# A change to a kernel

A Trainium2 kernel in raw Bass. Each change is traced through the code before it is run; then its result is given, and at the end why.

## The inputs

From the reference program:

~~~python
kernel_name = 'mk_macaron_d1_jaxref_r4_af1aa5'
~~~

The reference program's inputs, by name, type and shape:

~~~text
L0_attn_x: float32 [16, 1024, 256]
L0_attn_norm_w: float32 [256]
L0_attn_w_in: float32 [256, 1024]
L0_attn_conv_w: float32 [512, 1, 4]
L0_attn_conv_b: float32 [512]
L0_attn_w_x: float32 [512, 48]
L0_attn_w_dt: float32 [16, 512]
L0_attn_b_dt: float32 [512]
L0_attn_A_log: float32 [512, 16]
L0_attn_D: float32 [512]
L0_attn_w_out: float32 [512, 256]
L0_ffn_w_gate: float32 [704, 256]
L0_ffn_w_up: float32 [704, 256]
L0_ffn_w_down: float32 [256, 704]
~~~

## The kernel

This version passes the check below. Parts that the changes do not touch are left out, as marked.

~~~python
import concourse.bass as bass
# ... lines 2 to 8 stand in the diff
AX = mybir.AxisListType
P = 128
SEQS, L, D = 16, 1024, 256
DI, NS, TAPS = 512, 16, 4
RANK = 16
# ... lines 14 to 19 stand in the diff
NT = L // P
KD = D // P
ND = DI // P
FK = -(-FF // P)
HALF = 512
LN_EPS = 1e-5
RMS_EPS = 2.0 ** -23
TO_STEP = float(2 ** 22)
# ... lines 28 to 34 stand in the diff
    return ap.unsqueeze(2).to_broadcast([rows, n, BLK])
def macaron_kernel(nc, x, norm_w, w_in, conv_w, conv_b, w_x, w_dt, b_dt, a_log, d_skip, w_out,
                   w_gate, w_up, w_down, out):
    ctx = ExitStack()
    with ctx:
        sb = lambda name, shape, dt=F32: ctx.enter_context(nc.sbuf_tensor(name, shape, dt))
# ... lines 41 to 47 left out
        delta = sb("delta", [P, ND, L])
        du = sb("du", [P, ND, L])
        decay = sb("decay", [P, ND, L])
# ... lines 51 to 73 stand in the diff
        cb = sb("cb", [P, ND])
        dsk = sb("dsk", [P, ND])
# ... lines 76 to 86 left out
        XB, HB = D // BLK, FF // BLK
        x_scale, xr = sb("x_scale", [P, 2, XB]), sb("x_inv", [P, XB])
        xa = sb("x_absmax", [P, XB])
        h_scale, hr = sb("h_scale", [P, 2, HB]), sb("h_inv", [P, HB])
        ha = sb("h_absmax", [P, HB])
        ps = ctx.enter_context(nc.psum_tensor("ps", [P, 8 * HALF], F32))
# ... lines 93 to 104 stand in the diff
        S = {n: sem(n) for n in names}
        def clear_semaphores():
# ... lines 107 to 128 left out
        V, A, G, T = nc.vector, nc.scalar, nc.gpsimd, nc.tensor
        def grid_ops(src, dst, mag, absmax, scale, inv, rows, n):
            r = slice(0, rows)
            return [
                lambda: V.tensor_reduce(absmax[r], blocks(src), AX.X, ALU.max, apply_absolute_value=True),
                lambda: V.tensor_scalar(inv[r], absmax[r], SIXTH_UP, TINY, ALU.mult, ALU.max),
                lambda: V.reciprocal(inv[r], inv[r]),
                lambda: V.tensor_scalar(scale[r], absmax[r], SIXTH, TINY, ALU.mult, ALU.max),
                lambda: V.tensor_tensor(blocks(dst), blocks(src), spread(inv[r], rows, n), ALU.mult),
                lambda: V.tensor_scalar(mag.bitcast(I32), dst.bitcast(I32), 0x7F800000, 0x00400000,
                                        ALU.bitwise_and, ALU.bitwise_or),
                lambda: V.tensor_scalar(mag, mag, 1.5, TO_STEP, ALU.max, ALU.mult),
                lambda: V.tensor_tensor(dst, dst, mag, ALU.add),
                lambda: V.tensor_tensor(dst, dst, mag, ALU.subtract),
                lambda: V.tensor_tensor(blocks(dst), blocks(dst), spread(scale[r], rows, n), ALU.mult),
            ]
        n_full = FF // P
        rest = FF - n_full * P
# ... lines 147 to 159 left out
        with nc.Block() as block:
            @block.sync
            def _(sp):
# ... lines 163 to 178 left out
                load(nw[:, :], norm_w.rearrange("(c p) -> p c", p=P), allow_slow_non_contiguous=True)
                load(x_in[:, :, :], x[0].rearrange("(t p) d -> p t d", p=P))
# ... lines 181 to 199 stand in the diff
                A.activation(a_neg[:, :, :], a_neg[:, :, :], ACT.Exp).then_inc(S["prep_a"], 1)
            @block.vector
            def _(v):
                done = 0
                def link(ins):
                    nonlocal done
                    done += 1
# ... lines 207 to 220 stand in the diff
                turns = 0
                for raw, rows, dsts, factor in tiles_w:
# ... lines 223 to 226 left out
                    for k, dst in enumerate(dsts):
# ... lines 228 to 230 left out
                        link(V.tensor_scalar(dst, bank(k % 8)[0:kk, 0:rows], factor, None, ALU.mult))
            @block.tensor
# ... lines 233 to 239 stand in the diff
                    for k, dst in enumerate(dsts):
                        kk = dst.shape[0]
                        T.transpose(bank(k % 8)[0:kk, 0:rows], raw[:, k * P:k * P + kk],
                                    ident[0:rows, 0:rows]).then_inc(S["prep_t"], 1)
# ... lines 244 to 248 left out
        PAIR = [bank(4, 2), bank(6, 2)]
# ... lines 250 to 253 left out
        dt_pair = lambda d: PAIR[(d + 1) % 2]
        def half(buffer, e):
# ... lines 256 to 261 stand in the diff
            s = x[b] if isinstance(b, int) else x[bass.ds(b, 1)].rearrange("o l d -> (o l) d")
            return s.rearrange("(t p) d -> p t d", p=P)
        def out_rows(b, tt):
# ... lines 265 to 275 stand in the diff
            n = len(tiles)
            steps = []
            of = lambda i, name, *args, cost=0: steps.append((cost, name, i, *args)) if 0 <= i < n else None
            def x_all(i):
                if i < n and (i == 0 or tiles[i][0] != tiles[i - 1][0]):
                    steps.append((3500, "stats", tiles[i][0]))
                for k, c in enumerate(X_COST):
                    of(i, "x_step", k, cost=c)
            x_all(0)
# ... lines 285 to 312 stand in the diff
            add = lambda name, *args, room=0: steps.append((room, name, *args))
            add("stats", MIX, room=ROOM["stats"])
            for k in range(NT):
# ... lines 316 to 322 left out
            for d in range(ND):
# ... lines 324 to 326 left out
                for j in range(1, TAPS):
                    add("tap", d, j, room=ROOM["tap"])
# ... lines 329 to 380 stand in the diff
                add("gate_z", e, room=ROOM["gate_z"])
                if e + 2 < ND + 2:
                    add("project_z", e + 2)
# ... lines 384 to 397 left out
        def merged(long, short, share):
            whole = sum(c for c, *_ in long) * share
            part = sum(c for c, *_ in short) or 1
            order, at, done, gone = [step[1:] for step in short[:LEAD]], LEAD, 0, 0
            for step in long:
                order.append(step[1:])
                gone += step[0]
                while at < len(short) and done * whole <= gone * part:
                    order.append(short[at][1:])
# ... lines 407 to 421 stand in the diff
                    parts[name](*args)
        def turn(mix, tiles, load_next, store_of):
            n_tiles = len(tiles)
            order = merged(mixer_steps(), ffn_steps(tiles), SHARE) if mix else [q[1:] for q in ffn_steps(tiles)]
            place = {g: k for k, g in enumerate(q[1] for q in order if q[0] == "stats")}
            src_of = {MIX: x_mid, **FFN_SRC}
            n_store = sum(1 for which, _ in tiles if which == FFN2)
# ... lines 429 to 438 stand in the diff
                        sp.wait_ge(S["loaded"], 16)
                    if n_store:
                        sp.wait_ge(S["stored"], 16 * n_store)
                @block.gpsimd
                def _(g):
                    def stats(grp):
# ... lines 445 to 462 left out
                    def delta_u(d):
                        g.wait_ge(S["delta_done"], d + 1)
                        G.tensor_tensor(du[:, d, :], delta[:, d, :], u[:, d, :], ALU.mult).then_inc(S["du_done"], 1)
                    def feed(n, d):
                        if n == 0:
                            g.wait_ge(S["du_done"], d + 1)
                        elif n == 1:
# ... lines 470 to 477 stand in the diff
                            g.wait_ge(S["sp_step"], 2 * d + 1)
                            G.tensor_tensor(drive[:, d, :], du[:, d, :], drive[:, d, :], ALU.subtract)\
# ... lines 480 to 485 left out
                    def accumulate(n, k):
                        if k in SIDE:
                            at = len(SIDE) * n + SIDE.index(k)
                            g.wait_ge(S["side_read"], at + 1)
                            if n:
                                g.wait_ge(*sums(n - 1, k))
                            else:
                                g.wait_ge(S["y_init"], NT)
                            G.tensor_tensor(y[:, k, :], y[:, k, :], side[:, :], ALU.add).then_inc(S["side_sum"], 1)
                    def x_step(i, k):
                        xq, xm = xq2[:, i % 2, :], xm2[:, i % 2, :]
                        if k == 8:
                            g.wait_ge(S["x_magic_done"], i + 1)
                            G.tensor_tensor(xq, xq, xm, ALU.add).then_inc(S["x_round"], 1)
                        elif k == 9:
                            g.wait_ge(S["x_round"], 2 * i + 1)
                            G.tensor_tensor(xq, xq, xm, ALU.subtract).then_inc(S["x_round"], 1)
                        elif k == 10:
                            g.wait_ge(S["x_round"], 2 * i + 2)
# ... lines 505 to 511 stand in the diff
                            if k > H_HAND:
                                g.wait_ge(S["h_round"], (11 - H_HAND) * i + k - H_HAND)
                            G.tensor_tensor(hq, hq, mag, ALU.add if k == 9 else ALU.subtract).then_inc(S["h_round"], 1)
                        elif k == 11:
                            if H_HAND < 11:
                                g.wait_ge(S["h_round"], (11 - H_HAND) * (i + 1))
# ... lines 518 to 523 left out
                def _(a):
# ... lines 525 to 536 left out
                    def tap0(d):
                        a.wait_ge(S["xs_ps"], d + 1)
                        A.activation(drive[:, d, :], PAIR[d % 2], ACT.Identity, bias=cb[:, d:d + 1],
                                     scale=cw[:, d, TAPS - 1:TAPS]).then_inc(S["tap0_done"], 1)
                    def tanh_u(d):
                        a.wait_ge(S["conv_done"], d + 1)
# ... lines 543 to 551 stand in the diff
                            .then_inc(S["c_sb"], 1)
                    def shift_dt(d):
                        a.wait_ge(S["dt_done"], d + 1)
# ... lines 555 to 578 stand in the diff
                        else:
                            a.wait_ge(S["scan_done"], ND * (n - 1) + d + 1)
# ... lines 581 to 593 stand in the diff
                    def x_turn(i):
                        a.wait_ge(S["xqT_ps"], i + 1)
                        A.activation(xqT[:, :, :].rearrange("p c t -> p (c t)"), b3[:, 0:KD * P], ACT.Copy)\
                            .then_inc(S["xqT_sb"], 1)
                    def gate_up(i, k):
# ... lines 599 to 603 left out
                    def h_turn(i):
                        a.wait_ge(S["hqT_ps"], 2 * i + 1)
                        A.activation(hqT[:, 0:4, :].rearrange("p c t -> p (c t)"), b3, ACT.Copy)\
                            .then_inc(S["hqT_sb"], 1)
                    def h_turn_rest(i):
                        a.wait_ge(S["hqT_ps"], 2 * i + 2)
                        A.activation(hqT[:, 4, :], b3[:, 0:P], ACT.Copy)
                        A.activation(hqT[0:FF - 5 * P, 5, :], b3[0:FF - 5 * P, P:2 * P], ACT.Copy)\
# ... lines 612 to 618 stand in the diff
                @block.tensor
                def _(t):
                    def turn_in(c):
                        t.wait_ge(S["xn_done"], NT)
                        for k in range(NT):
                            last = T.transpose(PAIR[c][:, k * P:(k + 1) * P], xn[:, k, c * P:(c + 1) * P], ident[:, :])
                        last.then_inc(S["xnT_ps"], 1)
                    def project_in(d):
# ... lines 627 to 629 left out
                        for k in range(2):
                            for c in range(KD):
                                last = T.matmul(PAIR[d % 2][:, k * HALF:(k + 1) * HALF], win[:, c, d * P:(d + 1) * P],
                                                xnT[:, c, k * HALF:(k + 1) * HALF],
                                                start=(c == 0), stop=(c == KD - 1))
                        last.then_inc(S["xs_ps"], 1)
                    def project_x():
                        t.wait_ge(S["conv_done"], ND - 1)
# ... lines 638 to 644 stand in the diff
                    def turn_c():
                        t.wait_ge(S["xd_sb"], 1)
                        t.wait_ge(S["conv_done"], ND)
                        for k in range(NT):
                            last = T.transpose(PAIR[1][:, k * 2 * NS:(k + 1) * 2 * NS],
                                               bsb[0:2 * NS, 0, k * P:(k + 1) * P], ident[0:2 * NS, 0:2 * NS])
# ... lines 651 to 660 stand in the diff
                            last = T.matmul(dt_pair(d)[:, k * HALF:(k + 1) * HALF],
                                            wdt[ROW_DT:ROW_DT + RANK, d * P:(d + 1) * P],
                                            bsb[ROW_DT:ROW_DT + RANK, 0, k * HALF:(k + 1) * HALF],
                                            start=True, stop=True)
# ... lines 665 to 688 stand in the diff
                        else:
                            t.wait_ge(S["y_init"], NT)
                        for d in range(ND):
                            if k == 0:
                                t.wait_ge(S["scan_done"], ND * n + d + 1)
# ... lines 694 to 703 stand in the diff
                            t.wait_ge(S["late_done"], e - ND - 1)
                        for c in range(KD):
                            last = T.matmul(bank(4 + e % 2), win[:, c, DI + d * P:DI + (d + 1) * P],
                                            xnT[:, c, k * HALF:(k + 1) * HALF],
                                            start=(c == 0), stop=(c == KD - 1))
                        last.then_inc(S["z_ps"], 1)
# ... lines 710 to 716 stand in the diff
                            last = T.transpose(bank(6 + e % 2)[:, j * P:(j + 1) * P],
                                               y[:, k * NT // 2 + j, d * P:(d + 1) * P], ident[:, :])
                        last.then_inc(S["yT_ps"], 1)
                    def project_out(k2):
                        t.wait_ge(S["f_done"], ND if k2 < 2 else 2 * ND)
                        t.wait_ge(S["z_done"], ND + 1 + k2)
                        for k in (2 * k2, 2 * k2 + 1):
                            for d in range(ND):
                                last = T.matmul(bank(4 + k2 % 2)[:, (k % 2) * D:(k % 2 + 1) * D],
                                                du[:, d, k * P:(k + 1) * P], wout[:, d, :],
                                                start=(d == 0), stop=(d == ND - 1))
# ... lines 728 to 735 stand in the diff
                    def gate_up(i, k):
                        t.wait_ge(S["xqT_sb"], i + 1)
                        if i:
                            t.wait_ge(S["h_done"], i)
                        lo, hi = GU_EDGES[k:k + 2]
                        for c in range(KD):
                            last = T.matmul(gu_ps[:, lo:hi], xqT[:, c, :], wgu[:, c, lo:hi],
                                            start=(c == 0), stop=(c == KD - 1))
                        if k == 3:
# ... lines 745 to 751 stand in the diff
                        for c in range(4):
                            last = T.transpose(b3[:, c * P:(c + 1) * P], hq[:, c * P:(c + 1) * P], ident[:, :])
                        last.then_inc(S["hqT_ps"], 1)
                    def h_turn_rest(i):
                        t.wait_ge(S["hqT_sb"], 2 * i + 1)
# ... lines 757 to 760 left out
                    def down(i, k):
                        if k == 0:
                            t.wait_ge(S["hqT_sb"], 2 * i + 2)
                            t.wait_ge(S["xqT_sb"], min(i + 3, n_tiles))
                        kk = min(P, FF - k * P)
                        ins = T.matmul(b3[:, D:2 * D], hqT[0:kk, k, :], wd[0:kk, k, :],
                                       start=(k == 0), stop=(k == FK - 1))
# ... lines 768 to 774 stand in the diff
                def _(v):
                    counts = {}
                    def chain(name, ins):
                        counts[name] = counts.get(name, 0) + 1
                        ins.then_inc(S[name], 1)
                        return counts[name]
# ... lines 781 to 794 left out
                    def tap(d, j):
# ... lines 796 to 805 left out
                        else:
                            ins.then_inc(S["conv_done"], 1)
                    def act_u(d):
# ... lines 809 to 835 stand in the diff
                                        ALU.add, ALU.add).then_inc(S["dt_done"], 1)
                    def softplus(d, k):
                        if k == 0:
                            v.wait_ge(S["e_done"], d + 1)
# ... lines 840 to 844 left out
                    def scan(n, d):
                        v.wait_ge(S["decay_done"], ND * n + d + 1)
                        v.wait_ge(S["drive_done"], ND * n + d + 1)
# ... lines 848 to 854 stand in the diff
                            v.wait_ge(*sums(n - 1, k))
                        V.scalar_tensor_tensor(y[:, k, :], bank(6 + k % 2), csb[:, k, NS + n:NS + n + 1],
                                               y[:, k, :], ALU.mult, ALU.add).then_inc(S["y_acc"], 1)
# ... lines 858 to 873 left out
                    def x_step(i, k):
# ... lines 875 to 884 left out
                        elif k <= 7:
                            v.wait_ge(S["xq_step"], counts["xq_step"])
                            ins = grid_ops(xq, xq, xm, xa, x_scale[:, i % 2, :], xr, P, XB)[k - 1]()
                            if k == 7:
                                ins.then_inc(S["x_magic_done"], 1)
# ... lines 890 to 907 stand in the diff
                            else:
                                v.wait_ge(S["h_step"], counts["h_step"])
                            if k == 5 and i >= 2:
# ... lines 911 to 917 stand in the diff
                                chain("h_step", ins)
                    def ffn_out(i):
                        grp, tt = tiles[i]
                        v.wait_ge(S["down_ps"], i + 1)
                        if mix and grp == FFN1:
                            v.wait_ge(S["resid_done"], 2)
# ... lines 924 to 930 stand in the diff
            clear_semaphores()
        tiles_of = lambda which: [(which, k) for k in range(NT)]
# ... lines 933 to 942 left out
def kernel(**inputs):
# ... lines 944 to 948 left out
    for name in _INS:
        a = np.ascontiguousarray(inputs[name])
        arrays[f"in_{name}"] = a
        args.append(nc.dram_tensor(f"in_{name}", a.shape, mybir.dt.from_np(a.dtype), kind="ExternalInput").ap())
    args.append(nc.dram_tensor("out_0", (SEQS, L, D), F32, kind="ExternalOutput").ap())
# ... lines 954 to 956 left out
~~~

## The check

Each version is built for the chip and then run in the instruction-level simulator with its race detector on. The run must end, and the outputs must be finite and agree with the reference within bounds. A version can fail by a data race, a semaphore race, a deadlock, NaN or inf, wrong values, a read of memory that it has not written, or a refusal by the build. The simulator fills memory that was never written with NaN and refuses most reads of bytes that still belong to an earlier tile. The race detector takes semaphore waits and drains, with what follows from them, as order. Queue order serves between TensorE's matmuls and transposes, except in the row-tile case below; on another engine it does not order a compute instruction's write after an earlier compute instruction's read, whatever the distance. It also counts as data races, when nothing orders them, two engines on one PSUM bank and 32-partition quadrant, reads included; two matmuls from different row tiles of one tiling mode into one bank and quadrant; and two Pool instructions in which different Q7 cores both read or both write the same 16 partitions, the cores being counted from each operand's start partition. A wait on an engine's compute instruction covers its earlier compute instructions. Most reads of SBUF or PSUM bytes last written under another tensor's name are refused, padding included.

## Change 1, to the kernel above

~~~diff
--- before.py
+++ after.py
@@ -2,7 +2,6 @@
 from concourse import mybir
 from contextlib import ExitStack
 F32 = mybir.dt.float32
-BF16 = mybir.dt.bfloat16
 I32 = mybir.dt.int32
 ALU = mybir.AluOpType
 ACT = mybir.ActivationFunctionType
@@ -14,6 +13,7 @@
 FF = 704
 BLK = 16
 SHARE = 0.92
+KEPT = (1, 5)
 H_HAND = 11
 LEAD = 12
 SIDE = (3,)
@@ -28,7 +28,8 @@
 SIXTH = 1.0 / 6.0
 SIXTH_UP = (1.0 / 6.0) * (1.0 + 2.0 ** -22)
 TINY = 1e-12
-ROW_B, ROW_C, ROW_DT = 0, NS, 96
+ROW_B, ROW_C, ROW_DT = 0, NS, 2 * NS
+ROWS = 3 * NS
 def blocks(ap):
     return ap.rearrange("p (a b) -> p a b", b=BLK)
 def spread(ap, rows, n):
@@ -51,23 +52,23 @@
         drive = sb("drive", [P, ND, L])
         h = sb("h", [P, ND, L])
         bsb = sb("bsb", [P, 2, L])
-        b_parts = sb("b_parts", [96, L], BF16)
+        b_rows = nc.dram_tensor("b_rows", (NS, L), F32, kind="Internal").ap()
         csb = sb("csb", [P, NT, 2 * NS])
         xq2 = sb("xq2", [P, 2, D])
         xm2 = sb("xm2", [P, 2, D])
         th = sb("th", [P, FF])
         hq2 = sb("hq2", [P, 2, FF])
-        hm = sb("hm", [P, FF])
+        hm2 = sb("hm2", [P, 2, FF])
         side = sb("side", [P, DI])
+        kept = sb("kept", [P, len(KEPT), DI])
         xqT = sb("xqT", [P, KD, P])
         hqT = sb("hqT", [P, FK, P])
         wgu = sb("wgu", [P, KD, 2 * FF])
         wd = sb("wd", [P, FK, D])
         win = sb("win", [P, KD, 2 * DI])
-        wx = sb("wx", [P, ND, P])
+        wx = sb("wx", [P, ND, ROWS])
         wdt = sb("wdt", [P, DI])
         wout = sb("wout", [P, ND, D])
-        sel = sb("sel", [96, NS, P], BF16)
         ident = sb("ident", [P, P])
         a_neg = sb("a_neg", [P, ND, NS])
         cw = sb("cw", [P, ND, TAPS])
@@ -93,12 +94,11 @@
         bank = lambda k, n=1: ps[:, k * HALF:(k + n) * HALF]
         gu_ps = ps[:, 0:2 * FF]
         b3 = bank(3)
-        b_ps = bank(4, 2)
         names = """loaded stored prep_v prep_p prep_a prep_t
             stats_done rstd_done xl_done sq_done rr_done xn_done resid_done xnT_ps xnT_sb xs_ps
-            tap0_done conv_done tanh_u_done u_done xd_ps xd_sb split_step split_done cT_ps c_sb dt_ps
+            tap0_done conv_done tanh_u_done u_done xd_ps xd_sb b_out b_in_even b_in_odd kept_read kept_sum kept_out cT_ps c_sb dt_ps
             dt_done e_step e_done ln_done sp_step sp_rest delta_done du_done ud_done udT_ps y_init
-            b_bc_ps b_sb decay_done drive_done scan_done hT_ps y_acc side_read side_sum
+            decay_done drive_done scan_done hT_ps y_acc side_read side_sum
             tap_step xq_step x_magic_done x_round xq_done xqT_ps xqT_sb gu_done tanh_g_done h_done h_step
             q_done h_round hq_done hqT_ps hqT_sb down_ps ffn_done
             z_ps yT_ps tanh_z_done z_done f_done o_ps late_done stat_step""".split()
@@ -181,19 +181,13 @@
                 sp.wait_ge(S["loaded"], 16 * n_loads[0])
             @block.gpsimd
             def _(g):
-                G.memset(ident[:, :], 0.0)
                 G.memset(m_half[:, :], -0.5)
                 G.memset(wd[:, :, :], 0.0)
                 G.memset(hqT[:, :, :], 0.0)
-                G.memset(sel[:, :, :], 0.0).then_inc(S["prep_p"], 1)
+                G.memset(ident[:, :], 0.0).then_inc(S["prep_p"], 1)
                 g.wait_ge(S["prep_p"], 1)
                 G.affine_select(out=ident[:, :], in_=ident[:, :], compare_op=ALU.not_equal, fill=1.0,
                                 base=0, pattern=[[-1, P]], channel_multiplier=1).then_inc(S["prep_p"], 1)
-                for k in range(3):
-                    G.affine_select(out=sel[:, :, :], in_=sel[:, :, :], compare_op=ALU.not_equal, fill=1.0,
-                                    base=-32 * k, pattern=[[-1, NS], [0, P]],
-                                    channel_multiplier=1).then_inc(S["prep_p"], 1)
-                    g.wait_ge(S["prep_p"], 3 + k)
             @block.scalar
             def _(a):
                 a.wait_ge(S["loaded"], 16 * n_loads[0])
@@ -207,14 +201,12 @@
                     ins.then_inc(S["prep_v"], 1)
                     v.wait_ge(S["prep_v"], done)
                 v.wait_ge(S["loaded"], 16 * n_loads[0])
-                v.wait_ge(S["prep_p"], 5)
+                v.wait_ge(S["prep_p"], 2)
                 link(V.tensor_scalar(cw[:, :, :], cw[:, :, :], 0.5, None, ALU.mult))
                 link(V.tensor_scalar(cb[:, :], cb[:, :], 0.5, None, ALU.mult))
                 link(V.tensor_scalar(win[:, :, DI:2 * DI], win[:, :, DI:2 * DI], 0.5, None, ALU.mult))
                 wxr = drive[:, 1, 0:ND * 3 * NS].rearrange("p (c n) -> p c n", c=ND)
-                link(V.memset(wx[:, :, :], 0.0))
-                for k in range(3):
-                    link(V.tensor_copy(wx[:, :, 32 * k:32 * k + 2 * NS], wxr[:, :, RANK:RANK + 2 * NS]))
+                link(V.tensor_copy(wx[:, :, ROW_B:ROW_B + 2 * NS], wxr[:, :, RANK:RANK + 2 * NS]))
                 link(V.tensor_copy(wx[:, :, ROW_DT:ROW_DT + RANK], wxr[:, :, 0:RANK]))
                 v.wait_ge(S["prep_a"], 1)
                 link(V.tensor_scalar(a_neg[:, :, :], a_neg[:, :, :], -1.0, None, ALU.mult))
@@ -233,7 +225,7 @@
             def _(t):
                 t.wait_ge(S["prep_p"], 2)
                 t.wait_ge(S["loaded"], 16 * n_loads[0])
-                at = 3 + 1 + 3 + 1 + 1
+                at = 3 + 2 + 1
                 for raw, rows, dsts, factor in tiles_w:
                     at += 10
                     t.wait_ge(S["prep_v"], at)
@@ -256,6 +248,10 @@
             return buffer[:, e % ND, (e // ND) * HALF:(e // ND + 1) * HALF]
         def state(n):
             return (drive, h)[n % 2]
+        def b_of(n):
+            return bsb[:, (n + 1) % 2, :]
+        def b_in(n):
+            return S["b_in_odd" if n % 2 else "b_in_even"], 16 * (n // 2 + 1)
         def wide(d):
             return y[:, 2 * d:2 * d + 2, :].rearrange("p a b -> p (a b)")
         def seq_rows(b):
@@ -265,11 +261,10 @@
             s = out[b] if isinstance(b, int) else out[bass.ds(b, 1)].rearrange("o l d -> (o l) d")
             return s[tt * P:(tt + 1) * P, :]
         X_COST = [200, 335, 80, 170, 80, 335, 200, 200, 0, 0, 0]
-        GU_COST, DOWN_COST = 1200, 430
         H_COST = [800, 800, 800, 90, 350, 90, 800, 430, 430, 800, 800, 0]
-        ROOM = dict(stats=0, layer_norm=0, tap=0, act_u=0, split=0, shift_dt=0, gated=0, late=0, scan_0=2000,
+        ROOM = dict(gate_up=1200, down=430, stats=0, layer_norm=0, tap=0, act_u=0, shift_dt=0, gated=0, late=0, skip_start=0, scan_0=2000,
                     rms_norm=7000, turn_in=928, first_in=6000, project_in=5460, tanh_u=1110, project_x=12000,
-                    project_dt=4200, log=4000, softplus=1819, sum_start=595, first_feed=3000, scan=2000, state=1388,
+                    project_dt=4200, log=1000, softplus=1819, sum_start=595, first_feed=3000, scan=2000, state=1388,
                     accumulate=420, gate_z=2000, project_out=1500)
         GU_EDGES = [0, HALF, FF, 2 * HALF, 2 * FF]
         def ffn_steps(tiles):
@@ -285,28 +280,28 @@
             of(0, "x_turn")
             x_all(1)
             for k in range(4):
-                of(0, "gate_up", k, cost=GU_COST)
+                of(0, "gate_up", k, cost=ROOM["gate_up"])
             for i in range(n + 2):
                 of(i, "h_step", 0, cost=H_COST[0])
                 of(i - 2, "ffn_out", cost=340)
+                of(i + 1, "x_turn")
                 of(i, "h_step", 1, cost=H_COST[1])
+                for k in range(4):
+                    of(i + 1, "gate_up", k, cost=ROOM["gate_up"])
+                    of(i, "h_step", 2 + k, cost=H_COST[2 + k])
                 of(i - 1, "h_turn")
-                of(i, "h_step", 2, cost=H_COST[2])
-                of(i, "h_step", 3, cost=H_COST[3])
-                of(i - 1, "h_turn_rest")
-                of(i, "h_step", 4, cost=H_COST[4])
-                of(i, "h_step", 5, cost=H_COST[5])
-                of(i + 1, "x_turn")
                 of(i, "h_step", 6, cost=H_COST[6])
                 of(i, "h_step", 7, cost=H_COST[7])
-                for k in range(4):
-                    of(i + 1, "gate_up", k, cost=GU_COST)
-                    of(i, "h_step", 8 + k, cost=H_COST[8 + k])
-                for k in range(2):
-                    of(i - 1, "down", k, cost=DOWN_COST)
+                of(i - 1, "h_turn_rest")
+                of(i, "h_step", 8, cost=H_COST[8])
+                of(i, "h_step", 9, cost=H_COST[9])
+                for k in range(3):
+                    of(i - 1, "down", k, cost=ROOM["down"])
+                of(i, "h_step", 10, cost=H_COST[10])
+                of(i, "h_step", 11, cost=H_COST[11])
                 x_all(i + 2)
-                for k in range(2, FK):
-                    of(i - 1, "down", k, cost=DOWN_COST)
+                for k in range(3, FK):
+                    of(i - 1, "down", k, cost=ROOM["down"])
             return steps
         def mixer_steps():
             steps = []
@@ -329,52 +324,54 @@
                 add("tanh_u", d, room=ROOM["tanh_u"])
                 add("act_u", d, room=ROOM["act_u"])
             add("project_x", room=ROOM["project_x"])
-            for k in range(6):
-                add("split", k, room=ROOM["split"])
+            add("b_fetch", 0)
             add("turn_c")
             add("project_dt", 0, room=ROOM["project_dt"])
             for d in range(ND):
                 if d + 1 < ND:
                     add("project_dt", d + 1, room=ROOM["project_dt"])
                 add("shift_dt", d, room=ROOM["shift_dt"])
-            add("log", room=ROOM["log"])
+            add("b_fetch", 1)
             for d in range(ND):
-                add("skip_start", d)
+                add("log", d, room=ROOM["log"])
             for d in range(ND):
                 for k in range(4):
                     add("softplus", d, k, room=ROOM["softplus"])
                 add("delta_u", d)
+                add("skip_start", d, room=ROOM["skip_start"])
             for k in range(NT):
                 add("sum_start", k, room=ROOM["sum_start"])
-            for n in range(2):
-                add("spread_b", n)
+                if k - 2 in KEPT:
+                    add("keep", -1, k - 2)
             for n in range(2):
                 for d in range(ND):
                     if n == 0:
                         add("decay", 0, d)
                     add("feed", n, d, room=ROOM["first_feed"] if n == 0 else 0)
             for n in range(NS + 1):
-                if 2 <= n + 1 < NS:
-                    add("spread_b", n + 1)
                 for d in range(ND):
                     if n < NS:
                         add("scan", n, d, room=ROOM["scan" if n else "scan_0"])
                     if n + 1 < NS:
                         add("decay", n + 1, d)
-                    if n == NS and d == 0:
-                        add("project_z", 0)
-                        add("project_z", 1)
                     if n:
                         for k in (2 * d, 2 * d + 1):
                             add("accumulate", n - 1, k, room=ROOM["accumulate"])
                             if k + 2 < NT:
                                 add("turn_h", n - 1, k + 2)
+                            if k - 2 in KEPT:
+                                add("keep", n - 1, k - 2)
                 if 2 <= n + 1 < NS:
                     for d in range(ND):
                         add("feed", n + 1, d)
+                if 2 <= n + 2 < NS:
+                    add("b_fetch", n + 2)
                 if n < NS:
                     add("turn_h", n, 0)
                     add("turn_h", n, 1, room=ROOM["state"])
+            add("keep_out")
+            add("project_z", 0)
+            add("project_z", 1)
             add("turn_y", 0)
             add("turn_y", 1)
             for e in range(2 * ND):
@@ -407,15 +404,18 @@
                     done += short[at][0]
                     at += 1
             return order + [step[1:] for step in short[at:]]
+        by_vector = [k for k in range(NT) if k not in SIDE + KEPT]
         def sums(n, k, before=False):
+            if k in KEPT:
+                return S["kept_read"], len(KEPT) * n + KEPT.index(k) + 1
             if k in SIDE:
                 return S["side_read" if before else "side_sum"], len(SIDE) * n + SIDE.index(k) + 1
-            rest = [q for q in range(NT) if q not in SIDE]
-            return S["y_acc"], len(rest) * n + rest.index(k) + 1
-        def all_sums(wait, n):
-            wait(S["y_acc"], (NT - len(SIDE)) * (n + 1))
+            return S["y_acc"], len(by_vector) * n + by_vector.index(k) + 1
+        def all_sums(wait):
+            wait(S["y_acc"], len(by_vector) * NS)
             if SIDE:
-                wait(S["side_sum"], len(SIDE) * (n + 1))
+                wait(S["side_sum"], len(SIDE) * NS)
+            wait(S["kept_out"], len(KEPT))
         def take(order, parts):
             for name, *args in order:
                 if name in parts:
@@ -429,10 +429,23 @@
             with nc.Block() as block:
                 @block.sync
                 def _(sp):
-                    for i, (which, tt) in enumerate(tiles):
+                    def ffn_out(i):
+                        which, tt = tiles[i]
                         if which == FFN2:
                             sp.wait_ge(S["ffn_done"], i + 1)
                             sp.dma_start(out_rows(store_of, tt), x_late[:, tt, :]).then_inc(S["stored"], 16)
+                    def b_fetch(n):
+                        if n == 0:
+                            sp.wait_ge(S["xd_sb"], 1)
+                            sp.dma_start(b_rows, bsb[ROW_B:ROW_B + NS, 0, :]).then_inc(S["b_out"], 16)
+                            sp.wait_ge(S["b_out"], 16)
+                        elif n == 1:
+                            sp.wait_ge(S["c_sb"], 1)
+                            sp.wait_ge(S["dt_ps"], ND)
+                        else:
+                            sp.wait_ge(S["drive_done"], ND * (n - 1))
+                        sp.dma_start(b_of(n), b_rows[n].partition_broadcast(P)).then_inc(b_in(n)[0], 16)
+                    take(order, dict(ffn_out=ffn_out, b_fetch=b_fetch))
                     if load_next is not None:
                         sp.wait_ge(S["ffn_done"], n_tiles)
                         sp.dma_start(x_in[:, :, :], seq_rows(load_next)).then_inc(S["loaded"], 16)
@@ -470,8 +483,8 @@
                             g.wait_ge(S["udT_ps"], NT)
                         else:
                             g.wait_ge(S["hT_ps"], NT * (n - 1))
-                        g.wait_ge(S["b_sb"], n + 1)
-                        G.tensor_tensor(state(n)[:, d, :], du[:, d, :], bsb[:, n % 2, :], ALU.mult)\
+                        g.wait_ge(*b_in(n))
+                        G.tensor_tensor(state(n)[:, d, :], du[:, d, :], b_of(n), ALU.mult)\
                             .then_inc(S["drive_done"], 1)
                     def softplus(d, k):
                         if k == 2:
@@ -505,7 +518,7 @@
                             G.tensor_tensor(blocks(xq), blocks(xq), spread(x_scale[:, i % 2, :], P, XB), ALU.mult)\
                                 .then_inc(S["xq_done"], 1)
                     def h_step(i, k):
-                        hq, mag = hq2[:, i % 2, :], hm[:, :]
+                        hq, mag = hq2[:, i % 2, :], hm2[:, i % 2, :]
                         if k == H_HAND:
                             g.wait_ge(S["q_done"], i + 1)
                         if H_HAND <= k < 11:
@@ -543,9 +556,7 @@
                         A.activation(wide(d), drive[:, d, :], ACT.Tanh).then_inc(S["tanh_u_done"], 1)
                     def project_x():
                         a.wait_ge(S["xd_ps"], 1)
-                        A.activation(bsb[0:2 * NS, 0, :], PAIR[0][0:2 * NS, :], ACT.Copy).then_inc(S["xd_sb"], 1)
-                        A.activation(bsb[ROW_DT:ROW_DT + RANK, 0, :], PAIR[0][ROW_DT:ROW_DT + RANK, :], ACT.Copy)\
-                            .then_inc(S["xd_sb"], 1)
+                        A.activation(bsb[0:ROWS, 0, :], PAIR[0][0:ROWS, :], ACT.Copy).then_inc(S["xd_sb"], 1)
                     def turn_c():
                         a.wait_ge(S["cT_ps"], 1)
                         A.activation(csb[:, :, :].rearrange("p t n -> p (t n)"), PAIR[1][:, 0:NT * 2 * NS], ACT.Copy)\
@@ -555,24 +566,17 @@
                         A.activation(du[:, d, :], delta[:, d, :], ACT.Abs).then_inc(S["e_step"], 1)
                         a.wait_ge(S["e_step"], d + 1)
                         A.activation(du[:, d, :], du[:, d, :], ACT.Exp, scale=-1.0).then_inc(S["e_done"], 1)
-                    def log():
-                        for d in range(ND):
-                            a.wait_ge(S["e_done"], d + 1)
-                            if d == 0:
-                                a.wait_ge(S["split_done"], 1)
-                            A.activation(wide(d), du[:, d, :], ACT.Ln, bias=1.0).then_inc(S["ln_done"], 1)
+                    def log(d):
+                        a.wait_ge(S["e_done"], d + 1)
+                        A.activation(wide(d), du[:, d, :], ACT.Ln, bias=1.0).then_inc(S["ln_done"], 1)
                     def skip_start(d):
                         a.wait_ge(S["resid_done"], 2)
                         A.activation(h[:, d, :], u[:, d, :], ACT.Copy, scale=dsk[:, d:d + 1]).then_inc(S["ud_done"], 1)
                     def sum_start(k):
                         a.wait_ge(S["delta_done"], ND)
                         a.wait_ge(S["udT_ps"], k + 1)
-                        A.activation(y[:, k, :], bank(6 + k % 2), ACT.Copy).then_inc(S["y_init"], 1)
-                    def spread_b(n):
-                        a.wait_ge(S["b_bc_ps"], n + 1)
-                        if n >= 2:
-                            a.wait_ge(S["drive_done"], ND * (n - 1))
-                        A.activation(bsb[:, n % 2, :], b_ps, ACT.Copy).then_inc(S["b_sb"], 1)
+                        to = kept[:, KEPT.index(k), :] if k in KEPT else y[:, k, :]
+                        A.activation(to, bank(6 + k % 2), ACT.Copy).then_inc(S["y_init"], 1)
                     def decay_of(n, d):
                         if n == 0:
                             a.wait_ge(S["du_done"], d + 1)
@@ -581,13 +585,23 @@
                         A.activation(decay[:, d, :], delta[:, d, :], ACT.Exp, scale=a_neg[:, d, n:n + 1])\
                             .then_inc(S["decay_done"], 1)
                     def accumulate(n, k):
-                        if k in SIDE:
+                        if k in KEPT:
+                            j = KEPT.index(k)
+                            a.wait_ge(S["hT_ps"], NT * n + k + 1)
+                            a.wait_ge(S["kept_sum"], len(KEPT) * n + j + 1)
+                            A.activation(kept[:, j, :], bank(6 + k % 2), ACT.Copy, scale=csb[:, k, NS + n:NS + n + 1])\
+                                .then_inc(S["kept_read"], 1)
+                        elif k in SIDE:
                             at = len(SIDE) * n + SIDE.index(k)
                             a.wait_ge(S["hT_ps"], NT * n + k + 1)
                             if at:
                                 a.wait_ge(S["side_sum"], at)
                             A.activation(side[:, :], bank(6 + k % 2), ACT.Copy, scale=csb[:, k, NS + n:NS + n + 1])\
                                 .then_inc(S["side_read"], 1)
+                    def keep_out():
+                        a.wait_ge(S["kept_sum"], len(KEPT) * (NS + 1))
+                        for j, k in enumerate(KEPT):
+                            A.activation(y[:, k, :], bank(4 + j), ACT.Copy).then_inc(S["kept_out"], 1)
                     def project_z(e):
                         a.wait_ge(S["z_ps"], e + 1)
                         A.activation(half(delta, e), bank(4 + e % 2), ACT.Tanh).then_inc(S["tanh_z_done"], 1)
@@ -612,7 +626,7 @@
                             .then_inc(S["hqT_sb"], 1)
                     take(order, dict(layer_norm=layer_norm, rms_norm=rms_norm, turn_in=turn_in, tap0=tap0,
                                      tanh_u=tanh_u, project_x=project_x, turn_c=turn_c, shift_dt=shift_dt,
-                                     log=log, skip_start=skip_start, sum_start=sum_start, spread_b=spread_b,
+                                     log=log, skip_start=skip_start, sum_start=sum_start, keep_out=keep_out,
                                      decay=decay_of, project_z=project_z, x_turn=x_turn, gate_up=gate_up,
                                      accumulate=accumulate,
                                      h_turn=h_turn, h_turn_rest=h_turn_rest))
@@ -638,7 +652,7 @@
                         for d in range(ND):
                             t.wait_ge(S["u_done"], d + 1)
                             for k in range(2):
-                                last = T.matmul(PAIR[0][:, k * HALF:(k + 1) * HALF], wx[:, d, :],
+                                last = T.matmul(PAIR[0][0:ROWS, k * HALF:(k + 1) * HALF], wx[:, d, :],
                                                 u[:, d, k * HALF:(k + 1) * HALF],
                                                 start=(d == 0), stop=(d == ND - 1))
                         last.then_inc(S["xd_ps"], 1)
@@ -651,10 +665,8 @@
                         last.then_inc(S["cT_ps"], 1)
                     def project_dt(d):
                         if d == 0:
-                            t.wait_ge(S["xd_sb"], 2)
+                            t.wait_ge(S["xd_sb"], 1)
                             t.wait_ge(S["c_sb"], 1)
-                        elif d == 1:
-                            t.wait_ge(S["split_step"], 2)
                         else:
                             t.wait_ge(S["dt_done"], d - 1)
                         for k in range(2):
@@ -665,24 +677,13 @@
                         last.then_inc(S["dt_ps"], 1)
                     def sum_start(k):
                         t.wait_ge(S["ud_done"], ND)
-                        if k < 2:
-                            t.wait_ge(S["dt_done"], ND)
-                        else:
+                        t.wait_ge(S["dt_done"], ND)
+                        if k >= 2:
                             t.wait_ge(S["y_init"], k - 1)
                         for d in range(ND):
                             last = T.transpose(bank(6 + k % 2)[:, d * P:(d + 1) * P],
                                                h[:, d, k * P:(k + 1) * P], ident[:, :])
                         last.then_inc(S["udT_ps"], 1)
-                    def spread_b(n):
-                        if n == 0:
-                            t.wait_ge(S["split_done"], 1)
-                            t.wait_ge(S["dt_done"], ND)
-                        else:
-                            t.wait_ge(S["b_sb"], n)
-                        for k in range(2):
-                            last = T.matmul(b_ps[:, k * HALF:(k + 1) * HALF], sel[:, n, :],
-                                            b_parts[:, k * HALF:(k + 1) * HALF], start=True, stop=True)
-                        last.then_inc(S["b_bc_ps"], 1)
                     def turn_h(n, k):
                         if n or k >= 2:
                             t.wait_ge(*sums(n if k >= 2 else n - 1, (k - 2) % NT, before=True))
@@ -694,10 +695,18 @@
                             last = T.transpose(bank(6 + k % 2)[:, d * P:(d + 1) * P],
                                                state(n)[:, d, k * P:(k + 1) * P], ident[:, :])
                         last.then_inc(S["hT_ps"], 1)
+                    def keep(n, k):
+                        j = KEPT.index(k)
+                        if n < 0:
+                            t.wait_ge(S["y_init"], k + 1)
+                        else:
+                            t.wait_ge(S["kept_read"], len(KEPT) * n + j + 1)
+                        T.matmul(bank(4 + j), ident[:, :], kept[:, j, :], start=(n < 0), stop=(n == NS - 1))\
+                            .then_inc(S["kept_sum"], 1)
                     def project_z(e):
                         d, k = e % ND, e // ND
                         if e < 2:
-                            t.wait_ge(S["b_sb"], NS)
+                            t.wait_ge(S["kept_out"], len(KEPT))
                         elif e < ND + 2:
                             t.wait_ge(S["z_done"], e - 1)
                         else:
@@ -710,7 +719,7 @@
                     def turn_y(e):
                         d, k = e % ND, e // ND
                         if e < 2:
-                            all_sums(t.wait_ge, NS - 1)
+                            all_sums(t.wait_ge)
                         else:
                             t.wait_ge(S["f_done"], e - 1)
                         for j in range(NT // 2):
@@ -728,8 +737,8 @@
                         last.then_inc(S["o_ps"], 1)
                     def x_turn(i):
                         t.wait_ge(S["xq_done"], i + 1)
-                        if i >= 2:
-                            t.wait_ge(S["hqT_sb"], 2 * (i - 1))
+                        if i >= 3:
+                            t.wait_ge(S["ffn_done"], i - 2)
                         for c in range(KD):
                             last = T.transpose(b3[:, c * P:(c + 1) * P], xq2[:, i % 2, c * P:(c + 1) * P], ident[:, :])
                         last.then_inc(S["xqT_ps"], 1)
@@ -745,7 +754,7 @@
                             last.then_inc(S["gu_done"], 1)
                     def h_turn(i):
                         t.wait_ge(S["hq_done"], i + 1)
-                        t.wait_ge(S["xqT_sb"], min(i + 2, n_tiles))
+                        t.wait_ge(S["xqT_sb"], min(i + 3, n_tiles))
                         if i:
                             t.wait_ge(S["ffn_done"], i)
                         hq = hq2[:, i % 2, :]
@@ -768,7 +777,7 @@
                         if k == FK - 1:
                             ins.then_inc(S["down_ps"], 1)
                     take(order, dict(turn_in=turn_in, project_in=project_in, project_x=project_x, turn_c=turn_c,
-                                     project_dt=project_dt, sum_start=sum_start, spread_b=spread_b, turn_h=turn_h,
+                                     project_dt=project_dt, sum_start=sum_start, turn_h=turn_h, keep=keep,
                                      project_z=project_z, turn_y=turn_y, project_out=project_out, x_turn=x_turn,
                                      gate_up=gate_up, h_turn=h_turn, h_turn_rest=h_turn_rest, down=down))
                 @block.vector
@@ -809,27 +818,6 @@
                         v.wait_ge(S["tanh_u_done"], d + 1)
                         V.scalar_tensor_tensor(u[:, d, :], wide(d), 1.0, drive[:, d, :], ALU.add, ALU.mult)\
                             .then_inc(S["u_done"], 1)
-                    def split(k):
-                        xd, r = PAIR[0], bsb[:, 1, :]
-                        mid = wide(0)[:, 0:L // 2].bitcast(BF16)
-                        if k == 0:
-                            v.wait_ge(S["u_done"], ND)
-                            v.wait_ge(S["xd_sb"], 2)
-                        else:
-                            v.wait_ge(S["split_step"], k)
-                        if k == 0:
-                            ins = V.tensor_copy(b_parts[:, :], xd[0:96, :])
-                        elif k == 1:
-                            ins = V.tensor_tensor(r[0:96, :], xd[0:96, :], b_parts[:, :], ALU.subtract)
-                        elif k == 2:
-                            ins = V.tensor_copy(mid[0:96, :], r[0:96, :])
-                        elif k == 3:
-                            ins = V.tensor_copy(b_parts[32:64, :], mid[32:64, :])
-                        elif k == 4:
-                            ins = V.tensor_tensor(r[64:96, :], r[64:96, :], mid[64:96, :], ALU.subtract)
-                        else:
-                            ins = V.tensor_copy(b_parts[64:96, :], r[64:96, :])
-                        ins.then_inc(S["split_done" if k == 5 else "split_step"], 1)
                     def shift_dt(d):
                         v.wait_ge(S["dt_ps"], d + 1)
                         V.tensor_scalar(delta[:, d, :], dt_pair(d), bdt[:, d:d + 1], bdt[:, d:d + 1],
@@ -848,7 +836,7 @@
                         V.tensor_tensor_scan(state(n)[:, d, :], decay[:, d, :], state(n)[:, d, :], 0.0,
                                              ALU.mult, ALU.add).then_inc(S["scan_done"], 1)
                     def accumulate(n, k):
-                        if k in SIDE:
+                        if k in SIDE + KEPT:
                             return
                         v.wait_ge(S["hT_ps"], NT * n + k + 1)
                         if n:
@@ -890,18 +878,18 @@
                             else:
                                 chain("xq_step", ins)
                     def h_step(i, k):
-                        hq = hq2[:, i % 2, :]
+                        hq, hm = hq2[:, i % 2, :], hm2[:, i % 2, :]
                         if k == 0:
                             v.wait_ge(S["tanh_g_done"], i + 1)
-                            if i and H_HAND < 11:
-                                v.wait_ge(S["h_round"], (11 - H_HAND) * i)
-                            elif i:
-                                v.wait_ge(S["q_done"], i)
-                            chain("h_step", V.scalar_tensor_tensor(hm[:, :], th[:, :], 1.0, gu_ps[:, 0:FF],
+                            if i >= 2 and H_HAND < 11:
+                                v.wait_ge(S["h_round"], (11 - H_HAND) * (i - 1))
+                            elif i >= 2:
+                                v.wait_ge(S["q_done"], i - 1)
+                            chain("h_step", V.scalar_tensor_tensor(hm, th[:, :], 1.0, gu_ps[:, 0:FF],
                                                                    ALU.add, ALU.mult))
                         elif k == 1:
                             v.wait_ge(S["h_step"], counts["h_step"])
-                            V.tensor_tensor(hm[:, :], hm[:, :], gu_ps[:, FF:2 * FF], ALU.mult).then_inc(S["h_done"], 1)
+                            V.tensor_tensor(hm, hm, gu_ps[:, FF:2 * FF], ALU.mult).then_inc(S["h_done"], 1)
                         elif k < H_HAND:
                             if k == 2:
                                 v.wait_ge(S["h_done"], i + 1)
@@ -911,7 +899,7 @@
                                 v.wait_ge(S["hq_done"], i - 1)
                             if k == 6 and i >= 2:
                                 v.wait_ge(S["hqT_ps"], 2 * i - 2)
-                            ins = grid_ops(hm[:, :], hq, hm[:, :], ha, h_scale[:, i % 2, :], hr, P, HB)[k - 2]()
+                            ins = grid_ops(hm, hq, hm, ha, h_scale[:, i % 2, :], hr, P, HB)[k - 2]()
                             if k == H_HAND - 1:
                                 ins.then_inc(S["q_done"], 1)
                             else:
@@ -924,7 +912,7 @@
                         V.scalar_tensor_tensor(FFN_DST[grp][:, tt, :], b3[:, D:2 * D], 0.5,
                                                FFN_SRC[grp][:, tt, :], ALU.mult, ALU.add)\
                             .then_inc(S["ffn_done"], 1)
-                    take(order, dict(stats=stats, layer_norm=layer_norm, tap=tap, act_u=act_u, split=split,
+                    take(order, dict(stats=stats, layer_norm=layer_norm, tap=tap, act_u=act_u,
                                      shift_dt=shift_dt, softplus=softplus, scan=scan, accumulate=accumulate,
                                      gate_z=gate_z, gated=gated, late=late, x_step=x_step,
                                      h_step=h_step, ffn_out=ffn_out))
~~~

### Trace

1. Hunks in order.
- `BF16` removed; `KEPT = (1, 5)`; `ROW_DT` 96 → 32, `ROWS = 48`.
- `b_parts`, `sel`, `b_ps` removed; DRAM `b_rows` [16, L]; `hm2` [P,2,FF]; `kept` [P,2,DI]; `wx` width 48.
- Semaphores: split and `b_bc_ps`/`b_sb` removed; `b_out`, `b_in_even`, `b_in_odd`, `kept_read`, `kept_sum`, `kept_out` added.
- Prep: `ident` memset last, `prep_p` wait 2, two `wx` copies, `at = 3 + 2 + 1`.
- `b_of`, `b_in`; costs; `ffn_steps` reordered (bank 3, `gu_ps`).
- `mixer_steps`: `b_fetch`, per-d `log`, `skip_start` later, `keep`, `keep_out`, `project_z` later.
- `sums`, `all_sums`; sync queue `ffn_out`, `b_fetch`; Pool `feed`, `h_step`.
- ScalarE: `project_x`, `log`, `sum_start`, `accumulate`, `keep_out` (banks 4, 5).
- TensorE: `project_x` 48 partitions, `project_dt` without `elif d == 1`, `sum_start`, `keep`, `project_z`, `turn_y`, `x_turn`, `h_turn`.
- VectorE: `split` removed, `accumulate`, `h_step` on `hm2`.

2. Prep. `prep_p` ends at 2 (memset, `affine_select`), which both waits name. The links before `tiles_w` are 3 scalings, 2 copies and the `a_neg` negation: 6, equal to `at`. The copies fill `wx` columns 0:32 and 32:48, the whole width, so the removed memset leaves nothing unwritten.

3. `ROW_DT = 32`. `project_x` writes `PAIR[0][0:48]` and ScalarE copies it to `bsb[0:48, 0]` with one `xd_sb` increment. `project_dt` reads `bsb[32:48]` and `wdt[32:48]`, both from partition 32. The load of `wdt` lies in lines left out; whether it follows `ROW_DT` is not printed.

4. `project_dt` after the removed branch. The code is now `if d == 0: ... else: t.wait_ge(S["dt_done"], d - 1)`. For d = 1 this is a wait for value 0, which orders nothing; whether the builder accepts it is not shown. `dt_pair(1) = PAIR[0]`, banks 4–5. Does anything unordered still touch them? The last reader is ScalarE's `project_x` copy, and d = 0 waited `xd_sb` 1 earlier on the TensorE queue. The VectorE reads of `split` are gone. d = 0 writes `PAIR[1]` after `c_sb` 1. d = 2 rewrites `PAIR[1]` after `dt_done` 1; d = 3 rewrites `PAIR[0]` after `dt_done` 2. The banks are ordered.

5. Are two row tiles in one bank? `turn_c` transposes from rows 0:32 into bank 6; `project_dt(0)` from rows 32:48 writes banks 6–7. The chain `cT_ps` → ScalarE → `c_sb` is a semaphore order between them. `sum_start` into banks 6/7 waits `dt_done` 4, and `keep` into banks 4/5 follows it.

6. `log(d)` writes `wide(d)`, last read by VectorE `act_u(d)`. The dropped `split_done` wait is replaced by a chain: TensorE `project_x` waits every `u_done`, then `dt_ps` → `dt_done` → `e_done`, which `log` waits.

7. `b_fetch`. n = 0: after `xd_sb` 1, `bsb[0:16, 0]` goes to `b_rows`, `b_out` 16 is waited, then row 0 is broadcast to slot (0+1)%2 = 1 with `b_in_even`. Slot 1 was last read by feed(14) of the previous block, across the block end. n = 1 writes slot 0 after `c_sb` 1 (`turn_c` has read it) and `dt_ps` 4 (all dt matmuls done). n = 2 writes slot 1 after `drive_done` 4, feed(0) complete. n = 15 writes slot 0 after `drive_done` 56, feed(13) complete. `feed(n)` waits 16·(n//2+1): 16, 16, 32, …, 128. Can DMA n+2 fill the count for n? The Trainium skill, "DMA: Bandwidth & Descriptors", warns of this when two DMAs in flight share a semaphore. DMA n+2 issues only after feed(n) has finished, which needed DMA n complete, so one DMA per semaphore is in flight. `b_fetch(n+2)` is listed at trip n, after feed(n) at trip n−1: no backward wait.

8. `kept`. `sum_start(1)` and `(5)` copy bank 7 into `kept`. `keep(-1, 1)` is added at k = 3 and `keep(-1, 5)` at k = 7, waiting `y_init` 2 and 6, with `start=True` into banks 4 and 5: `kept_sum` 1, 2. ScalarE `accumulate(0, 1)` waits `kept_sum` 1, so `kept[0]` has been read before it is overwritten; `accumulate(0, 5)` waits 2. `keep(n, k)` waits `kept_read` 2n+j+1 and gives `kept_sum` 2n+j+3, which is what `accumulate(n+1, k)` waits: 2(n+1)+j+1. `keep(15, 5)` gives 34 = `len(KEPT) * (NS + 1)`, the wait of `keep_out`. By the Trainium skill, "PSUM — Partial Sum Buffer", a first matmul clears the bits of its own bank only; the two groups use separate banks, and between them no printed step writes banks 4–5, since `spread_b` is gone and `project_z` waits `kept_out` 2.

9. Bank 7 turns. `turn_h(n, 3)` waits `kept_read` 2n+1; `turn_h(n, 5)` waits `side_read` n+1; `turn_h(n, 7)` waits `kept_read` 2n+2; `turn_h(n+1, 1)` waits `y_acc` 5n+5, with `by_vector = [0, 2, 4, 6, 7]`. Each overwrite follows its reader. `keep_out` writes `y[:, 1]` and `y[:, 5]`, last read as `wide(0)`, `wide(2)` in softplus, upstream of `delta_done` 4 which ScalarE waited. `turn_y` waits `y_acc` 80, `side_sum` 16, `kept_out` 2.

10. Bank 3 in the new order. Trip i: `ffn_out(i-2)`, `x_turn(i+1)`, `h_turn(i-1)`, `h_turn_rest(i-1)`, `down(i-1)`.
- `x_turn(j)` waits `ffn_done` j−2, meaning `ffn_out(j-3)` has read the bank; through `down(j-3)` this also covers `hqT_sb` 2(j−3)+2.
- `x_turn(1)`: is it ordered after ScalarE's `x_turn(0)` read? `gate_up(0)` stands between them on TensorE and waits `xqT_sb` 1. For `x_turn(2)`, `gate_up(1)` waits 2, and `h_turn(0)` comes later.
- ScalarE `x_turn(j)` overwrites `xqT`; `gate_up(j-1)` precedes TensorE's `x_turn(j)` and is covered by `xqT_ps`.
- `h_turn(i-1)` waits `xqT_sb` i+2, given by `x_turn(i+1)` earlier in the trip, and `ffn_done` i−1, given by `ffn_out(i-2)`. At the end the `min` caps at `n_tiles`.
- `down(i-1)` waits the same `xqT_sb` value and `hqT_sb` 2i.

11. `gate_up(i+1)` waits `h_done` i+1, from `h_step(i, 1)` just before it; `th` is rewritten only downstream of that. With `H_HAND = 11`, `h_step(i, 0)` waits `q_done` i−1 before reusing its `hm2` slot. `h_step(i, 6)` waits `hqT_ps` 2i−2, met by `h_turn_rest(i-2)` in trip i−1. All producers precede their waiters in the list.

12. Space per partition: added 2816 (`hm2`) + 4096 (`kept`) = 6912 bytes; removed 2048 + 4096 + 1280 = 7424. The total shrinks.

13. `skip_start(d)` writes `h`, read by `sum_start` after `ud_done` 4; feed(1) overwrites it after `udT_ps` 8. Its move changes no wait.

14. Weighing. No printed line shows an unordered access, a wrong count or a cycle. The riskiest new access is the broadcast DMA over `bsb` slot 0 in `b_fetch(1)`, closed by `sp.wait_ge(S["c_sb"], 1)` and `sp.wait_ge(S["dt_ps"], ND)`. Open points are the zero-valued wait in step 4 and the unprinted `wdt` load. The forecast is a pass.

Verdict before the run: it passes the check (chance of passing: 62 in 100).

### Result

The version passed the check.

## Why change 1 passed

A near version failed with a semaphore race:

~~~text
SemaphoreRace: Pool (I-1718) waits for semaphore $123 b_in >= 16, which can be met by SP (I-1609) (incremented it to 16) and also by SP (I-1612) (incremented it to 32): on hardware the wait may pass after either.
~~~

From that version to this one (the hunks that bear on the fault; 13 others are left out):

~~~diff
--- before.py
+++ after.py
@@ -97,5 +97,5 @@
         names = """loaded stored prep_v prep_p prep_a prep_t
             stats_done rstd_done xl_done sq_done rr_done xn_done resid_done xnT_ps xnT_sb xs_ps
-            tap0_done conv_done tanh_u_done u_done xd_ps xd_sb b_out b_in kept_read kept_sum kept_out cT_ps c_sb dt_ps
+            tap0_done conv_done tanh_u_done u_done xd_ps xd_sb b_out b_in_even b_in_odd kept_read kept_sum kept_out cT_ps c_sb dt_ps
             dt_done e_step e_done ln_done sp_step sp_rest delta_done du_done ud_done udT_ps y_init
             decay_done drive_done scan_done hT_ps y_acc side_read side_sum
@@ -251,4 +251,6 @@
         def b_of(n):
             return bsb[:, (n + 1) % 2, :]
+        def b_in(n):
+            return S["b_in_odd" if n % 2 else "b_in_even"], 16 * (n // 2 + 1)
         def wide(d):
             return y[:, 2 * d:2 * d + 2, :].rearrange("p a b -> p (a b)")
@@ -441,5 +445,5 @@
                         else:
                             sp.wait_ge(S["drive_done"], ND * (n - 1))
-                        sp.dma_start(b_of(n), b_rows[n].partition_broadcast(P)).then_inc(S["b_in"], 16)
+                        sp.dma_start(b_of(n), b_rows[n].partition_broadcast(P)).then_inc(b_in(n)[0], 16)
                     take(order, dict(ffn_out=ffn_out, b_fetch=b_fetch))
                     if load_next is not None:
@@ -480,5 +484,5 @@
                         else:
                             g.wait_ge(S["hT_ps"], NT * (n - 1))
-                        g.wait_ge(S["b_in"], 16 * (n + 1))
+                        g.wait_ge(*b_in(n))
                         G.tensor_tensor(state(n)[:, d, :], du[:, d, :], b_of(n), ALU.mult)\
                             .then_inc(S["drive_done"], 1)
~~~

The weakest place is the new stream of broadcast DMAs in `b_fetch`. The rule comes from the Trainium skill, "DMA: Bandwidth & Descriptors": DMA completion is not first-in first-out per issuing engine, and two DMAs in flight on one semaphore can fill each other's count, so each in-flight slot needs its own. The message agrees.

In the near version every fetch ended in `.then_inc(S["b_in"], 16)` and `feed` waited `g.wait_ge(S["b_in"], 16 * (n + 1))`. For n = 0 that is 16, the value in the message, so I-1718 is likely in `feed(0, d)`, and I-1609 and I-1612 are likely `b_fetch(0)` and `b_fetch(1)`. `b_fetch(1)` waits only `c_sb` and `dt_ps`, neither of which follows the first broadcast, so both can be in flight and `feed(0, d)` could read `b_of(0)` before it has landed.

This version closes it with `return S["b_in_odd" if n % 2 else "b_in_even"], 16 * (n // 2 + 1)`. Fetches 0 and 1 now count separately. Fetch n ≥ 2 waits `sp.wait_ge(S["drive_done"], ND * (n - 1))`, which means feed(n−2) has finished, and that feed waited for fetch n−2 in full. Each semaphore carries one DMA at a time. These lines are new; the kernel before the change moved B by matmul. On a chip: not run.

The trace in hindsight. The forecast was right. Step 7 decided it: it raised the shared-semaphore question and closed it with the `drive_done` wait, and its values recount correctly (56 for n = 15, 128 for the last feed). Step 14 ranked the overwrite of `bsb` slot 0 as the riskiest access, whereas the near version broke on the semaphore count that step 7 had closed. Step 3 left the `wdt` load open, step 9 rested on the reads of `wide(d)` in `softplus`, and step 11 on ScalarE's `gate_up` for `th`; all three are in left-out lines. Step 7 rested on the order at the block end, which no printed line shows. The result settles both open doubts for the simulator: the build accepts the wait for `dt_done` 0, and `wdt` agrees with `ROW_DT` = 32.

To carry over. When a change adds a stream of DMAs into alternating slots, check that each slot has its own semaphore and that the next DMA on that semaphore issues only after a wait that follows the previous one's full count.
